# A change to a kernel

A Trainium2 kernel in raw Bass. Each change is traced through the code before it is run; then its result is given, and at the end why.

## The inputs

From the reference program:

~~~python
kernel_name = 'mk_xattn_ffn_d2_seqx_r4_24dd04'
~~~

The reference program's inputs, by name, type and shape:

~~~text
x: float32 [16, 256, 256]
ctx_1024: float32 [16, 120, 256]
fside_BxSxS2_0: float32 [16, 256, 120]
mask_BxS2_bf1: bool [16, 120]
L0_xattn_Wq: float32 [1024, 256]
L0_xattn_Wkv: float32 [2048, 256]
L0_xattn_Wout: float32 [256, 1024]
L0_xattn_b_out: float32 [256]
L0_ffn_Wg: float32 [8, 256]
L0_ffn_W1: float32 [8, 512, 256]
L0_ffn_W2: float32 [8, 256, 512]
L0_ffn_W3: float32 [8, 512, 256]
L1_xattn_Wq: float32 [256, 256]
L1_xattn_bq: float32 [256]
L1_xattn_Wk: float32 [256, 256]
L1_xattn_bk: float32 [256]
L1_xattn_Wv: float32 [256, 256]
L1_xattn_bv: float32 [256]
L1_xattn_beta_risk: float32 []
L1_xattn_beta_prio: float32 []
L1_xattn_beta_impl: float32 []
L1_ffn_weight: float32 [256, 256]
L1_ffn_aux_weight1: float32 [256, 256]
L1_ffn_aux_weight2: float32 [256, 256]
L1_ffn_bias: float32 [256]
~~~

## The kernel

This version passes the check below. Parts that the changes do not touch are left out, as marked.

~~~python
from contextlib import ExitStack
import concourse.bass as bass
from concourse import mybir
ALU = mybir.AluOpType
ACT = mybir.ActivationFunctionType
AX = mybir.AxisListType
F32 = mybir.dt.float32
F32R = mybir.dt.float32r
I32 = mybir.dt.int32
U32 = mybir.dt.uint32
U8 = mybir.dt.uint8
BF16 = mybir.dt.bfloat16
P = 128
B, S, D = 16, 256, 256
J = 120
H, DH = 16, 64
INNER = H * DH
TT = S // P
KD = D // P
# ... lines 20 to 22 left out
NT = B * TT
E, CAP, HID = 8, 512, 512
# ... lines 25 to 56 left out
def first_attention(nc, io, x1_dram, xn1_dram, ident, scores):
    with ExitStack() as ctx:
        def sb(name, shape, dt=F32):
            return ctx.enter_context(nc.sbuf_tensor("a_" + name, shape, dt))
        def ps(name):
            return ctx.enter_context(nc.psum_tensor("ap_" + name, [P, 512], F32))
        def sem(name):
            return ctx.enter_context(nc.semaphore("a_" + name))
# ... lines 65 to 106 left out
        w_in = [sem(f"w_in{n}") for n in range(2)]
# ... lines 108 to 148 left out
        def count(kind, b, part):
# ... lines 150 to 197 left out
        def _(pe):
# ... lines 199 to 203 left out
            def job(beta, g, n):
# ... lines 205 to 218 left out
                elif kind == "v":
# ... lines 220 to 225 left out
                    for k in range(KD):
                        cols = slice(part * 512, part * 512 + 512)
# ... lines 228 to 239 left out
                elif kind == "q":
# ... lines 241 to 246 left out
                    for m in range(2):
                        mi = 2 * part + m
                        cols = slice(mi * P, mi * P + P)
# ... lines 250 to 302 left out
            def values(b, g):
# ... lines 304 to 307 left out
                for odd in range(2):
# ... lines 309 to 312 left out
                    for hh in range(2):
                        h = HG * g + 2 * hh + odd
                        cols = slice(h * DH, h * DH + DH)
# ... lines 316 to 331 left out
        def _(act):
# ... lines 333 to 340 left out
            def job(beta, g, n):
# ... lines 342 to 365 left out
                elif kind == "x1t":
                    if b.at_least(1):
                        act.wait_ge(made["gate"], b.n)
                    nc.scalar.copy(x1t[:, :, :].rearrange("p a b -> p (a b)"), bank[:, :]).then_inc(out["x1t"], 1)
# ... lines 370 to 391 left out
            def block_of(beta):
                for g in range(GROUPS):
# ... lines 394 to 403 left out
                    if g == 1 and beta.shift(2).real() and beta.shift(2).at_least(2):
# ... lines 405 to 407 left out
                        nc.scalar.copy(ctxh[c.par][:, :, :], ctxt[c.par][:, :, :]).then_inc(ctx_hi, 1)
            pipeline(act, block_of)
        @block.gpsimd
        def _(pool):
# ... lines 412 to 417 left out
            def shift(b, g):
                n = nth(b, g)
                for odd in range(2):
                    pool.wait_ge(maxed, 2 * n + odd + 1)
                    ap = prob[g % 4][:, odd, :, :]
                    nc.gpsimd.tensor_tensor(ap, ap, negmax[g % 2][:, odd, :].unsqueeze(2).to_broadcast([P, TT * 2, J]),
                                            ALU.add).then_inc(shifted, 1)
            def normalise(b, g):
                n = nth(b, g)
                pool.wait_ge(inverted, n + 1)
                for odd in range(2):
                    ap = prob[g % 4][:, odd, :, :]
                    nc.gpsimd.tensor_tensor(ap, ap, rden[g % 2][:, odd, :].unsqueeze(2).to_broadcast([P, TT * 2, J]),
                                            ALU.mult).then_inc(normed, 1)
# ... lines 432 to 447 left out
        def _(dve):
            def lower(out_ap, whole, hi, signal):
                return nc.vector.tensor_tensor(out_ap, whole, hi.bitcast(F32), ALU.subtract).then_inc(signal, 1)
            def statistics(which, b, src):
# ... lines 452 to 460 left out
                nc.vector.tensor_scalar(var[which][:, :], mv[which][:, :, 1], EPS, None, ALU.add).then_inc(var_done[which], 1)
# ... lines 462 to 475 left out
            nc.vector.tensor_scalar(bias[:, :, :].rearrange("p b j -> p (b j)"), mask8[:, :], -NEG, NEG, ALU.mult, ALU.add).then_inc(bias_set, 1)
# ... lines 477 to 487 left out
            def job(beta, g, n):
# ... lines 489 to 497 left out
                elif kind == "v":
                    dve.wait_ge(v_hi, 2 * b.n + part + 1)
                    cols = slice(part * 512, part * 512 + 512)
                    lower(vl[p][:, cols], bank[0:J, :], vh[p][:, cols], out["v"])
                elif kind == "y":
# ... lines 503 to 506 left out
                    nc.vector.tensor_tensor(x1[p][:, :, :], bank[:, :].rearrange("p (t c) -> p t c", t=TT),
                                            xres[p][:, :, :], ALU.add).then_inc(out["y"], 1)
                    dve.wait_ge(out["y"], b.n + 1)
                    nc.vector.tensor_tensor(x1[p][:, :, :], x1[p][:, :, :],
                                            bout[:, :].unsqueeze(1).to_broadcast([P, TT, D]), ALU.add).then_inc(x1_done, 1)
                    dve.wait_ge(x1_done, b.n + 1)
                    statistics(1, b, x1[p])
                else:
                    dve.wait_ge(made["gate"], b.n + 1)
                    nc.vector.tensor_copy(scores[:, :, bass.ds(TT * b.n, TT)].rearrange("p e t -> p t e"),
                                          bank[:, 0:TT * E].rearrange("p (t e) -> p t e", t=TT)).then_inc(out["gate"], 1)
            def add_bias(b, g):
# ... lines 519 to 521 left out
                for odd in range(2):
# ... lines 523 to 525 left out
                    nc.vector.tensor_tensor(prob[g % 4][:, odd, :, :], sim_ps[odd][:, 0:4 * J].rearrange("p (a j) -> p a j", j=J),
                                            bias[:, bass.ds(b.n, 1), :].to_broadcast([P, 4, J]), ALU.add).then_inc(biased, 1)
            def maxima(b, g):
                n = nth(b, g)
                for odd in range(2):
# ... lines 531 to 533 left out
                    nc.vector.tensor_reduce(negmax[g % 2][:, odd, :], prob[g % 4][:, odd, :, :], AX.X, ALU.max,
                                            negate=True).then_inc(maxed, 1)
            def sums(b, g):
# ... lines 537 to 540 left out
                nc.vector.tensor_reduce(den[g % 2][:, :, :], prob[g % 4][:, :, :, :], AX.X, ALU.add).then_inc(summed, 1)
# ... lines 542 to 556 left out
            def block_of(beta):
                for g in range(GROUPS):
# ... lines 559 to 581 left out
                        if c.at_least(2):
                            split_context(c)
                    if g == 3 and d.real():
                        if d.at_least(2):
                            dve.wait_ge(xn1_stored[d.par], 16 * d.turn)
# ... lines 587 to 593 stand in the diff
            return ctx.enter_context(nc.sbuf_tensor("r_" + name, shape, dt))
        def ps(name):
            return ctx.enter_context(nc.psum_tensor("rp_" + name, [P, 512], F32))
        def sem(name):
            return ctx.enter_context(nc.semaphore("r_" + name))
# ... lines 599 to 610 stand in the diff
        need = sb("need", [P, E])
        total = sb("total", wide)
        rank = sb("rank", wide)
        chosen = sb("chosen", wide, BF16)
        place = sb("place", wide)
        pmax, pneg = sb("pmax", [P, E]), sb("pneg", [P, E])
        grown = sb("grown", wide)
# ... lines 618 to 625 stand in the diff
        wv_t = sb("wv_t", [P, KD, D])
        w_t, a1_n, a2_n = sb("w_t", [P, KD, D]), sb("a1_n", [P, KD, D]), sb("a2_n", [P, KD, D])
        wa_t = sb("wa_t", [P, KD, D])
# ... lines 629 to 635 stand in the diff
        ctxt = [sb(f"ctxt{n}", [P, KD, J]) for n in range(2)]
        cnt_ps = [ps("cnt0"), ps("cnt1")]
        sum_ps = ps("sum")
        fold_ps = ps("fold")
        m_ps = [ps("m0"), ps("m1")]
# ... lines 641 to 648 stand in the diff
        slots_stored = sem("slots_stored")
        ctx_in = [sem(f"ctx_in{n}") for n in range(2)]
        folded, fold_read, bc_set = sem("folded"), sem("fold_read"), sem("bc_set")
        m_made, m_read, v_made, v_read = sem("m_made"), sem("m_read"), sem("v_made"), sem("v_read")
        block = ctx.enter_context(nc.Block())
        @block.sync
        def _(sp):
            for dst, name in ((wq_n, "wq1"), (wk_n, "wk1"), (wv_t, "wv1t"), (w_t, "ffwt"), (a1_n, "ffa1"), (a2_n, "ffa2")):
                sp.dma_start(dst[:, :, :], io[name]).then_inc(w_in, 16)
            sp.dma_start(bq[:, :], io["bq"]).then_inc(w_in, 16)
            sp.dma_start(bk[:, :], io["bk"]).then_inc(w_in, 16)
            sp.dma_start(bv[:, :], io["bv"].rearrange("(a c) -> a c", a=1)).then_inc(w_in, 16)
            for n in range(2):
                sp.dma_start(ctxt[n][:, :, :], io["ctxt"][n]).then_inc(ctx_in[n], 16)
            with sp.Fori(1, B // 2) as i:
                for c in range(2):
                    sp.wait_ge(v_made, 2 * i + (c - 1))
                    sp.dma_start(ctxt[c][:, :, :], io["ctxt"][2 * i + c]).then_inc(ctx_in[c], 16)
            sp.wait_ge(slot_set, E + 1)
            sp.dma_start(slots_dram.rearrange("e (a b) -> a e b", a=32), slot[:, :, :]).then_inc(slots_stored, 16)
            sp.wait_ge(slots_stored, 16)
        @block.gpsimd
        def _(pool):
            pool.memset(ones[:, :], 1.0).then_inc(ones_set, 1)
            pool.memset(onesf[:, :], 1.0).then_inc(ones_set, 1)
            pool.memset(tri[:, :], 0.0).then_inc(zero_tri, 1)
# ... lines 675 to 687 stand in the diff
                if folds:
                    pe.wait_ge(fold_read, folds)
                folds += 1
                for out_ap, terms in pairs:
                    for n, (lhs, rhs) in enumerate(terms):
                        last = nc.tensor.matmul(out_ap, lhs, rhs, start=n == 0, stop=n == len(terms) - 1)
# ... lines 694 to 713 stand in the diff
                    pe.wait_ge(m_read, 2 * i + (c - 1))
                for m in range(KD):
                    for k in range(KD):
                        nc.tensor.matmul(m_ps[c][:, m * J:(m + 1) * J], gt[:, k, cols(m)], ctxt[c][:, k, :],
                                         start=k == 0, stop=k == KD - 1)
                for k in range(KD):
                    last = nc.tensor.matmul(m_ps[c][:, 2 * J:3 * J], w2b[:, k, :], ctxt[c][:, k, :], start=k == 0, stop=k == KD - 1)
                last.then_inc(m_made, 1)
            def second_values(i, c):
                if not (isinstance(i, int) and i == 0):
                    pe.wait_ge(v_read, 2 * i + (c - 1))
                nc.tensor.matmul(v_ps[c][0:J, 0:D], onesf[0:1, 0:J], bv[0:1, :], start=True, stop=False)
# ... lines 726 to 745 stand in the diff
            prefix(2, equal[:, :, :].rearrange("p e t -> p (e t)"))
            prefix(3, chosen[:, :, :].rearrange("p e t -> p (e t)"))
# ... lines 748 to 766 stand in the diff
                for m in range(KD):
                    nc.scalar.activation(keys_m[:, bass.ds(KD * b + m, 1), :].rearrange("p a j -> p (a j)"), m_ps[c][:, m * J:(m + 1) * J], ACT.Identity, bias=u[:, m:m + 1])
                nc.scalar.activation(keys_bias[:, bass.ds(b, 1), :].rearrange("p a j -> p (a j)"), m_ps[c][:, 2 * J:3 * J], ACT.Identity, scale=D ** -0.5,
                                     bias=s0[:, 0:1]).then_inc(m_read, 1)
                act.wait_ge(v_made, 2 * i + (c + 1))
                nc.scalar.copy(values[:, bass.ds(b, 1), :].rearrange("p a j -> p (a j)"), v_ps[c][0:J, 0:D]).then_inc(v_read, 1)
            with act.Fori(0, B // 2) as i:
# ... lines 774 to 778 left out
        def _(dve):
            V = nc.vector
            done = [0]
            def then(ins):
# ... lines 783 to 837 stand in the diff
                then(V.tensor_copy(total[:, :, :].rearrange("p e t -> p (e t)"), cnt_ps[1][:, 0:E * NT]))
                then(V.tensor_tensor_scan(dst[:, :, :].rearrange("p e t -> p (e t)"), keep[:, :, :].rearrange("p e t -> p (e t)"),
                                          total[:, :, :].rearrange("p e t -> p (e t)"), 0.0, ALU.mult, ALU.add))
# ... lines 841 to 847 stand in the diff
            V.tensor_tensor(chosen[:, :, :], rank[:, :, :], over[:, :, :], ALU.add).then_inc(over_set, 1)
# ... lines 849 to 855 stand in the diff
            then(V.tensor_copy(total[:, :, :].bitcast(I32), place[:, :, :]))
# ... lines 857 to 868 stand in the diff
            def read_slots(e):
                dve.wait_ge(gathered, e + 1)
                V.tensor_copy(slotf[:, e, :, :].rearrange("p a b -> p (a b)"), v_ps[e % 2][0:32, 0:32]).then_inc(slot_set, 1)
# ... lines 872 to 884 stand in the diff
            dve.wait_ge(slot_set, E)
            V.scalar_tensor_tensor(out=slot[:, :, :], in0=slotf[:, :, 0, :], scalar=float(P), in1=slotf[:, :, 1, :],
                                   op0=ALU.mult, op1=ALU.add).then_inc(slot_set, 1)
def expert_loop(eng, body):
    for c in range(2):
        body(0, c)
    with eng.Fori(1, E // 2 - 1) as i:
# ... lines 892 to 895 left out
def experts(nc, io, x1_dram, xn1_dram, slots_dram, ident, expert_max, expert_inv):
    QT = CAP // P
    HT = HID // P
    with ExitStack() as ctx:
        def sb(name, shape, dt=F32):
            return ctx.enter_context(nc.sbuf_tensor("e_" + name, shape, dt))
        def ps(name):
            return ctx.enter_context(nc.psum_tensor("ep_" + name, [P, 512], F32))
        def sem(name):
            return ctx.enter_context(nc.semaphore("e_" + name))
# ... lines 906 to 909 left out
        slots = sb("slots", [P, E, QT], U32)
        xg = [sb(f"xg{n}", [P, QT, D]) for n in range(2)]
        xgh = sb("xgh", [P, KD, CAP], F32R)
        xgl = sb("xgl", [P, KD, CAP], F32R)
# ... lines 914 to 918 left out
        th = [sb(f"th{n}", [P, CAP]) for n in range(2)]
        gated = [sb(f"gated{n}", [P, CAP]) for n in range(2)]
        hid = [sb(f"hid{n}", [P, CAP]) for n in range(2)]
        hh = sb("hh", [P, HT, CAP], F32R)
        hl = sb("hl", [P, HT, CAP], F32R)
# ... lines 924 to 929 left out
        w_in = [sem(f"w_in{n}") for n in range(2)]
# ... lines 931 to 939 left out
        def _(sp):
            sp.dma_start(slots[:, :, :], slots_dram.rearrange("e (p q) -> p e q", p=P)).then_inc(slots_in, 16)
            sp.dma_start(wg[:, :, :].rearrange("p e c -> p (e c)"), io["wg"].rearrange("(a e) c -> a (e c)", a=1).to_broadcast([P, E * D])).then_inc(small_in, 16)
            def load(i, c):
                sp.dma_start(wraw[c][:, :, :], io["we"][2 * i + c]).then_inc(w_in[c], 16)
            load(0, 0)
            load(0, 1)
            with sp.Fori(1, E // 2) as i:
# ... lines 948 to 951 left out
        def _(pool):
# ... lines 953 to 957 left out
            def scatter(i, c):
                e = 2 * i + c
                pool.wait_ge(y_done, e + 1)
                for q in range(QT):
                    pool.indirect_dma_start(out=x1_dram, out_offset=bass.IndirectOffsetOnAxis(ap=slots[:, e, q:q + 1], axis=0),
                                            in_=y[c][:, q, :], in_offset=None, compute_op=ALU.add).then_inc(added[c], 16)
# ... lines 964 to 978 left out
        def _(pe):
# ... lines 980 to 993 left out
            def up(i, c):
# ... lines 995 to 999 left out
                for m in range(HT):
                    if not (isinstance(e, int) and e == 0 and m < 2):
                        pe.wait_ge(hid_done, HT * e + m - 1)
                    for bank, w in ((u_ps[m % 2], 0), (g_ps[m % 2], 1)):
                        for k in range(KD):
                            cols = slice(k * HID + m * P, k * HID + (m + 1) * P)
# ... lines 1006 to 1008 left out
            def down(i, c):
# ... lines 1010 to 1012 left out
                for q in range(QT):
                    if not (isinstance(e, int) and e == 0) and q % 2 == 0:
                        pe.wait_ge(y_done, e)
                    for m in range(HT):
                        rows, cols = slice(q * P, (q + 1) * P), slice(m * D, (m + 1) * D)
# ... lines 1018 to 1031 left out
        def _(act):
            def split_weights(i, c):
                e = 2 * i + c
                act.wait_ge(w_in[c], 16 * (i + 1))
                if not (isinstance(i, int) and i == 0):
                    act.wait_ge(y_made, 2 * e - 2)
                nc.scalar.copy(wh[c][:, :, :], wraw[c][:, :, :]).then_inc(w_hi, 1)
            def leading(i, c):
                e = 2 * i + c
                for k in range(KD):
# ... lines 1042 to 1044 left out
                    nc.scalar.copy(xgh[:, k, :], t_ps[k][:, :]).then_inc(t_hi, 1)
# ... lines 1046 to 1049 left out
            def body(i, c):
# ... lines 1051 to 1053 left out
                for m in range(HT):
# ... lines 1055 to 1061 left out
                    nc.scalar.copy(hh[:, m, :], hid[m % 2][:, :]).then_inc(h_hi, 1)
# ... lines 1063 to 1078 left out
        def _(dve):
            V = nc.vector
            V.tensor_scalar(negmax[:, :], expert_max[:, :], -1.0, None, ALU.mult).then_inc(signs, 1)
            V.tensor_scalar(halfinv[:, :], expert_inv[:, :], 0.5, None, ALU.mult).then_inc(signs, 1)
            dve.wait_ge(small_in, 16)
            dve.wait_ge(signs, 2)
            def score(i, c):
# ... lines 1086 to 1089 left out
                for q in range(QT):
                    dve.wait_ge(products, QT * e + q) if not (isinstance(e, int) and e == 0 and q == 0) else None
                    V.tensor_tensor(prod[:, :], xg[c][:, q, :], wg[:, bass.ds(e, 1), :].rearrange("p a c -> p (a c)"), ALU.mult).then_inc(signs, 1)
                    dve.wait_ge(signs, QT * e + (q + 3))
                    V.tensor_reduce(gate[c][:, q:q + 1], prod[:, :], AX.X, ALU.add).then_inc(products, 1)
# ... lines 1095 to 1107 left out
            def body(i, c):
                e = 2 * i + c
                dve.wait_ge(exped, e + 1)
                V.tensor_scalar(weight[c][:, :], weight[c][:, :], halfinv[:, bass.ds(e, 1)], None, ALU.mult).then_inc(weighted, 1)
                for m in range(HT):
                    dve.wait_ge(tanh_done, HT * e + (m + 1))
                    V.scalar_tensor_tensor(out=gated[m % 2][:, :], in0=th[m % 2][:, :], scalar=1.0, in1=u_ps[m % 2][:, :],
                                           op0=ALU.add, op1=ALU.mult).then_inc(gated_done, 1)
# ... lines 1116 to 1132 left out
def second_layer(nc, io, x2_dram, out_dram, ident, second):
    _, keys_m, keys_bias, values, ffn_w = second
    SC = D ** -0.5
    with ExitStack() as ctx:
        def sb(name, shape, dt=F32):
            return ctx.enter_context(nc.sbuf_tensor("l_" + name, shape, dt))
# ... lines 1139 to 1141 left out
        def sem(name):
            sems.append(ctx.enter_context(nc.semaphore("l_" + name)))
            return sems[-1]
# ... lines 1145 to 1221 left out
        def _(pe):
# ... lines 1223 to 1231 left out
            def scores(b):
# ... lines 1233 to 1279 left out
        def _(act):
            act.wait_ge(coef_set, 2)
            def sides(b):
# ... lines 1283 to 1285 left out
                nc.scalar.mul(sided[b.c % 2][:, :, :], side[b.c % 2][:, :, :], coef[:, 0:1]).then_inc(sided_a, 1)
            def xt_copy(which, b):
# ... lines 1288 to 1290 left out
                nc.scalar.copy(xt[which][:, :, :].rearrange(flat), xt_ps[which][:, :]).then_inc(xt_out[which], 1)
            def exps(b):
# ... lines 1293 to 1295 left out
                for t in range(TT):
                    last = nc.scalar.activation(att[b.c % 2][:, t, :], att[b.c % 2][:, t, :], ACT.Exp, bias=negmax[:, t:t + 1],
                                                accum_out=den[:, t:t + 1])
                last.then_inc(exped, 1)
            def pt_copy(b):
# ... lines 1301 to 1303 left out
                nc.scalar.copy(pt[:, :], pt_ps[0:J, 0:S]).then_inc(pt_out, 1)
# ... lines 1305 to 1322 left out
        def _(pool):
# ... lines 1324 to 1328 left out
            def add_keys(b):
                pool.wait_ge(sided_a, b.n + 1)
                nc.gpsimd.tensor_tensor(sided[b.c % 2][:, :, :], sided[b.c % 2][:, :, :],
                                        keys_bias[:, bass.ds(b.n, 1), :].to_broadcast([P, TT, J]), ALU.add).then_inc(sided_b, 1)
            def finish(b):
# ... lines 1334 to 1336 left out
                nc.gpsimd.tensor_tensor(res[b.c % 2][:, :, :], pre[:, :, :], x3[b.c % 4][:, :, :], ALU.add).then_inc(res_done, 1)
# ... lines 1338 to 1347 left out
        def _(dve):
            V = nc.vector
            dve.wait_ge(small_in, 32)
            V.tensor_tensor(coef[:, :], betas[:, 0:1], betas[:, 1:2], ALU.add).then_inc(pre_set, 1)
# ... lines 1352 to 1354 left out
            def statistics(which, b, src):
# ... lines 1356 to 1364 left out
                V.tensor_scalar(var[which][:, :], mv[which][:, :, 1], EPS, None, ALU.add).then_inc(var_done[which], 1)
# ... lines 1366 to 1373 left out
            def add_side(b):
# ... lines 1375 to 1378 left out
                V.scalar_tensor_tensor(out=att[b.c % 2][:, :, :], in0=sim_ps[:, 0:TT * J].rearrange("p (t j) -> p t j", t=TT), scalar=SC,
                                       in1=sided[b.c % 2][:, :, :], op0=ALU.mult, op1=ALU.add).then_inc(att_done, 1)
# ... lines 1381 to 1383 left out
                V.tensor_reduce(negmax[:, :], att[b.c % 2][:, :, :], AX.X, ALU.max, negate=True).then_inc(max_done, 1)
# ... lines 1385 to 1387 left out
            def attended(b):
# ... lines 1389 to 1392 left out
                for t in range(TT):
                    last = V.scalar_tensor_tensor(out=x3[b.c % 4][:, t, :], in0=pv_ps[:, t * D:(t + 1) * D], scalar=rden[:, t:t + 1],
                                                  in1=x2[b.c % 4][:, t, :], op0=ALU.mult, op1=ALU.add)
# ... lines 1396 to 1398 left out
            def biased(b):
# ... lines 1400 to 1402 left out
                V.tensor_tensor(pre[:, :, :], ff_ps[:, :].rearrange("p (t c) -> p t c", t=TT),
                                bias_w[:, :].unsqueeze(1).to_broadcast([P, TT, D]), ALU.add).then_inc(pre_done, 1)
# ... lines 1405 to 1428 left out
def make_identity(nc, ident):
    with nc.semaphore("identity_zero") as zeroed, nc.Block() as block:
        @block.gpsimd
        def _(pool):
            pool.memset(ident[:, :], 0.0).then_inc(zeroed, 1)
            pool.wait_ge(zeroed, 1)
            pool.affine_select(out=ident[:, :], in_=ident[:, :], compare_op=ALU.not_equal, fill=1.0, base=0,
# ... lines 1436 to 1442 left out
def layout(inputs):
# ... lines 1444 to 1446 left out
    ctx = a["ctx_1024"].transpose(0, 2, 1).reshape(B, KD, P, J).transpose(0, 2, 1, 3)
    return {
# ... lines 1449 to 1457 left out
        "bq": a["L1_xattn_bq"].reshape(KD, P).T, "bk": a["L1_xattn_bk"].reshape(KD, P).T, "bv": a["L1_xattn_bv"],
    }
def program(nc, io, out_dram):
    x1_dram = nc.dram_tensor("x1", [B * S, D], F32, kind="Internal").ap()
    xn1_dram = nc.dram_tensor("xn1", [B * S, D], F32, kind="Internal").ap()
    slots_dram = nc.dram_tensor("slot_tokens", [E, CAP], U32, kind="Internal").ap()
    with ExitStack() as ctx:
        def sb(name, shape, dt=F32):
            return ctx.enter_context(nc.sbuf_tensor(name, shape, dt))
        ident = sb("ident", [P, P])
        scores = sb("scores", [P, E, NT])
        make_identity(nc, ident)
        first_attention(nc, io, x1_dram, xn1_dram, ident, scores)
# ... lines 1471 to 1477 stand in the diff
    import numpy as np
    import concourse.bacc as bacc
    from concourse.bass_utils import run_bass_kernel_spmd
    nc = bacc.Bacc("TRN2", target_bir_lowering=False, num_devices=1)
    arrays, io = {}, {}
    for name, a in layout(inputs).items():
        a = np.ascontiguousarray(a)
        arrays[f"in_{name}"] = a
        io[name] = nc.dram_tensor(f"in_{name}", a.shape, mybir.dt.from_np(a.dtype), kind="ExternalInput").ap()
    out_dram = nc.dram_tensor("out", [B, S, D], F32, kind="ExternalOutput").ap()
    program(nc, io, out_dram)
    result = run_bass_kernel_spmd(nc, [arrays], core_ids=[0])
    return result.results[0]["out"]
~~~

## The check

Each version is built for the chip and then run in the instruction-level simulator with its race detector on. The run must end, and the outputs must be finite and agree with the reference within bounds. A version can fail by a data race, a semaphore race, a deadlock, NaN or inf, wrong values, a read of memory that it has not written, or a refusal by the build. The simulator fills memory that was never written with NaN and refuses most reads of bytes that still belong to an earlier tile. The race detector takes semaphore waits and drains, with what follows from them, as order. Queue order serves between TensorE's matmuls and transposes, except in the row-tile case below; on another engine it does not order a compute instruction's write after an earlier compute instruction's read, whatever the distance. It also counts as data races, when nothing orders them, two engines on one PSUM bank and 32-partition quadrant, reads included; two matmuls from different row tiles of one tiling mode into one bank and quadrant; and two Pool instructions in which different Q7 cores both read or both write the same 16 partitions, the cores being counted from each operand's start partition. A wait on an engine's compute instruction covers its earlier compute instructions. Most reads of SBUF or PSUM bytes last written under another tensor's name are refused, padding included.

## Change 1, to the kernel above

~~~diff
--- before.py
+++ after.py
@@ -587,7 +587,7 @@
                             dve.wait_ge(made["x1t"], d.n - 1)
                         normal(1, d, x1[d.par], xn1[d.par], xn1_done)
             pipeline(dve, block_of)
-def route(nc, io, scores, slots_dram, expert_max, expert_inv, second):
+def route(nc, io, ident, scores, slots_dram, expert_max, expert_inv, second):
     gt, keys_m, keys_bias, values, ffn_w = second
     with ExitStack() as ctx:
         def sb(name, shape, dt=F32):
@@ -599,12 +599,19 @@
         wide = [P, E, NT]
         ones = sb("ones", [P, P], BF16)
         tri = sb("tri", [P, P], BF16)
+        blocks = sb("blocks", [P, P])
         keep = sb("keep", [P, E, NT])
         iota = sb("iota", [P, 32], I32)
         row = sb("row", [P, 1], I32)
-        tile_no = sb("tile_no", [P, 32])
+        values_of = sb("values_of", [P, 32, NT], BF16)
+        tile_no = sb("tile_no", [P, NT], BF16)
         row_no = sb("row_no", [P, 1])
-        bit, cand, sign, limit, kept, key = (sb(n, [P, E], U32) for n in ("bit", "cand", "sign", "limit", "kept", "key"))
+        turned = sb("turned", [P, 2, P])
+        reached = sb("reached", [P, 2, P], BF16)
+        count2 = sb("count2", [P, 2])
+        bits = [sb(f"bits{n}", [P, 2], U32) for n in range(2)]
+        cand, flipped, back = (sb(n, [P, 2], U32) for n in ("cand", "flipped", "back"))
+        limits = sb("limits", [P, 2, P], U32)
         count = sb("count", [P, E])
         over = sb("over", wide, BF16)
         equal = sb("equal", wide, BF16)
@@ -618,8 +625,9 @@
         gsum = sb("gsum", [P, E])
         onesf = sb("onesf", [P, P])
         place_hi, place_lo = sb("place_hi", wide), sb("place_lo", wide)
-        A = [sb(f"A{n}", [P, NT, 32], BF16) for n in range(2)]
-        C = [sb(f"C{n}", [P, NT, 2, 16], BF16) for n in range(2)]
+        high, low = sb("high", wide, BF16), sb("low", wide, BF16)
+        A = [sb(f"A{n}", [P, 32, NT], BF16) for n in range(2)]
+        C = [sb(f"C{n}", [P, 2, 16, NT], BF16) for n in range(2)]
         slot = sb("slot", [32, E, 16], U32)
         slotf = sb("slotf", [32, E, 2, 16])
         wq_n, wk_n = sb("wq_n", [P, KD, D]), sb("wk_n", [P, KD, D])
@@ -629,7 +637,6 @@
         bq, bk = sb("bq", [P, KD]), sb("bk", [P, KD])
         bv = sb("bv", [1, D])
         bqb = sb("bqb", [P, KD, P])
-        w2 = sb("w2", [P, KD])
         w2b = sb("w2b", [P, KD, P])
         u = sb("u", [P, KD])
         s0 = sb("s0", [P, 1])
@@ -641,8 +648,9 @@
         v_ps = [ps("v0"), ps("v1")]
         w_in = sem("w_in")
         consts, ones_set, zero_tri, tri_set, iota_set = sem("consts"), sem("ones_set"), sem("zero_tri"), sem("tri_set"), sem("iota_set")
-        bit_set, cand_set, sign_set, limit_set = sem("bit_set"), sem("cand_set"), sem("sign_set"), sem("limit_set")
-        over_set, counted, count_set, kept_set, key_set = sem("over_set"), sem("counted"), sem("count_set"), sem("kept_set"), sem("key_set")
+        blocks_zero, blocks_set, turn_made, turn_read = sem("blocks_zero"), sem("blocks_set"), sem("turn_made"), sem("turn_read")
+        bit_set, cand_set, flip_set, back_set = sem("bit_set"), sem("cand_set"), sem("flip_set"), sem("back_set")
+        over_set, counted, limits_set = sem("over_set"), sem("counted"), sem("limits_set")
         step_done, ranked = sem("step_done"), sem("ranked")
         max_set, max_all, grown_set = sem("max_set"), sem("max_all"), sem("grown_set")
         onehot, gathered, slot_set = sem("onehot"), sem("gathered"), sem("slot_set")
@@ -675,13 +683,23 @@
             pool.wait_ge(zero_tri, 1)
             pool.affine_select(out=tri[:, :], in_=tri[:, :], compare_op=ALU.is_gt, fill=1.0, base=0,
                                pattern=[[-1, P]], channel_multiplier=1).then_inc(tri_set, 1)
+            pool.memset(blocks[:, :], 0.0).then_inc(blocks_zero, 1)
+            pool.wait_ge(blocks_zero, 1)
+            for e in range(4):
+                pool.memset(blocks[e * NT:(e + 1) * NT, e * NT:(e + 1) * NT], 1.0).then_inc(blocks_set, 1)
             pool.iota(iota[:, :], pattern=[[1, 32]], base=0, channel_multiplier=0).then_inc(iota_set, 1)
             pool.iota(row[:, :], pattern=[[0, 1]], base=0, channel_multiplier=1).then_inc(iota_set, 1)
+            pool.memset(keep[:, :, :], 1.0).then_inc(consts, 1)
+            pool.wait_ge(consts, 1)
+            pool.memset(keep[:, :, 0:1], 0.0).then_inc(consts, 1)
+            pool.wait_ge(iota_set, 2)
+            nc.gpsimd.tensor_copy(values_of[:, :, :], iota[:, :].unsqueeze(2).to_broadcast([P, 32, NT])).then_inc(consts, 1)
+            nc.gpsimd.tensor_copy(tile_no[:, :], iota[:, :]).then_inc(consts, 1)
+            nc.gpsimd.tensor_copy(row_no[:, :], row[:, :]).then_inc(consts, 1)
             pool.wait_ge(max_set, 1)
             nc.gpsimd.partition_all_reduce(expert_max[:, :], pmax[:, :], P, bass.bass_isa.ReduceOp.max).then_inc(max_all, 1)
         @block.tensor
         def _(pe):
-            pe.wait_ge(w_in, 16 * 9)
             folds = 0
             def fold(out_cols, pairs, signal=True):
                 nonlocal folds
@@ -694,20 +712,17 @@
                 last.then_inc(folded, 1)
             def cols(t):
                 return slice(t * P, (t + 1) * P)
-            fold(None, [(fold_ps[:, m * D:(m + 1) * D], [(wk_n[:, k, cols(m)], wq_n[:, k, :]) for k in range(KD)]) for m in range(KD)])
-            fold(None, [(fold_ps[:, m * D:(m + 1) * D], [(a1_n[:, k, cols(m)], w_t[:, k, :]) for k in range(KD)]) for m in range(KD)])
-            fold(None, [(fold_ps[:, m * D:(m + 1) * D], [(wa_t[:, k, cols(m)], a2_n[:, k, :]) for k in range(KD)]) for m in range(KD)])
-            pe.wait_ge(bc_set, 1)
-            fold(None, [(fold_ps[:, m:m + 1], [(wq_n[:, k, cols(m)], bk[:, k:k + 1]) for k in range(KD)]) for m in range(KD)]
-                 + [(fold_ps[:, 2 + m:3 + m], [(wk_n[:, k, cols(m)], bq[:, k:k + 1]) for k in range(KD)]) for m in range(KD)]
-                 + [(fold_ps[:, 4:5], [(bqb[:, k, :], bk[:, k:k + 1]) for k in range(KD)])])
-            pe.wait_ge(fold_read, 3)
-            pe.wait_ge(bc_set, 2)
-            pe.wait_ge(ones_set, 2)
+            def fold_squares(n):
+                lhs, rhs = ((wk_n, wq_n), (a1_n, w_t), (wa_t, a2_n))[n]
+                fold(None, [(fold_ps[:, m * D:(m + 1) * D], [(lhs[:, k, cols(m)], rhs[:, k, :]) for k in range(KD)]) for m in range(KD)])
+            def fold_columns():
+                pe.wait_ge(bc_set, 1)
+                fold(None, [(fold_ps[:, m:m + 1], [(wq_n[:, k, cols(m)], bk[:, k:k + 1]) for k in range(KD)]) for m in range(KD)]
+                     + [(fold_ps[:, 2 + m:3 + m], [(wk_n[:, k, cols(m)], bq[:, k:k + 1]) for k in range(KD)]) for m in range(KD)]
+                     + [(fold_ps[:, 4:5], [(bqb[:, k, :], bk[:, k:k + 1]) for k in range(KD)])])
             def tally(n, c):
                 pe.wait_ge(over_set, n + 1)
-                nc.tensor.matmul(cnt_ps[c % 2][:, 0:E * NT], ones[:, :], over[:, :, :].rearrange("p e t -> p (e t)"),
-                                 start=True, stop=True).then_inc(counted, 1)
+                nc.tensor.matmul(cnt_ps[c % 2][:, 0:2], blocks[:, :], count2[:, :], start=True, stop=True).then_inc(counted, 1)
             def second_keys(i, c):
                 pe.wait_ge(ctx_in[c], 16 * (i + 1))
                 if not (isinstance(i, int) and i == 0):
@@ -726,20 +741,44 @@
                 for k in range(KD):
                     last = nc.tensor.matmul(v_ps[c][0:J, 0:D], ctxt[c][:, k, :], wv_t[:, k, :], start=False, stop=k == KD - 1)
                 last.then_inc(v_made, 1)
-            def four_bits(i):
+            for h in range(2):
+                last = nc.tensor.transpose(sum_ps[:, h * P:(h + 1) * P],
+                                           scores[:, 4 * h:4 * h + 4, :].rearrange("p e t -> p (e t)"), ident[:, :])
+            last.then_inc(turn_made, 1)
+            pe.wait_ge(blocks_set, 4)
+            tally(0, 0)
+            tally(1, 1)
+            pe.wait_ge(w_in, 16 * 9)
+            fold_squares(0)
+            tally(2, 0)
+            fold_squares(1)
+            tally(3, 1)
+            fold_squares(2)
+            fold_columns()
+            pe.wait_ge(bc_set, 2)
+            pe.wait_ge(ones_set, 2)
+            def pair(i, bits):
                 for c in range(2):
-                    tally(4 * i + 2 * c, 0)
+                    if bits:
+                        tally(4 * i + (2 * c + 4), 0)
                     second_keys(i, c)
-                    tally(4 * i + (2 * c + 1), 1)
+                    if bits:
+                        tally(4 * i + (2 * c + 5), 1)
                     second_values(i, c)
-            four_bits(0)
-            with pe.Fori(1, B // 2) as i:
-                four_bits(i)
+            pair(0, True)
+            with pe.Fori(1, B // 2 - 1) as i:
+                pair(i, True)
             def prefix(n, src):
                 pe.wait_ge(over_set, 32 + n)
-                pe.wait_ge(tri_set, 1)
                 nc.tensor.matmul(cnt_ps[1][:, 0:E * NT], ones[:, :], src, start=True, stop=True)
                 nc.tensor.matmul(cnt_ps[0][:, 0:E * NT], tri[:, :], src, start=True, stop=True).then_inc(counted, 1)
+            pe.wait_ge(bc_set, 4)
+            pe.wait_ge(limits_set, 1)
+            for h in range(2):
+                last = nc.tensor.transpose(fold_ps[:, h * P:(h + 1) * P], limits[:, h, :].bitcast(F32), ident[:, :])
+            last.then_inc(counted, 1)
+            pair(B // 2 - 1, False)
+            pe.wait_ge(tri_set, 1)
             pe.wait_ge(over_set, 33)
             nc.tensor.matmul(sum_ps[:, 0:E * NT], ones[:, :], over[:, :, :].rearrange("p e t -> p (e t)"),
                              start=True, stop=True).then_inc(counted, 1)
@@ -748,19 +787,27 @@
             pe.wait_ge(grown_set, 3)
             nc.tensor.matmul(sum_ps[:, 0:E], onesf[:, :], gsum[:, :], start=True, stop=True).then_inc(counted, 1)
             for e in range(E):
-                pe.wait_ge(onehot, e + 1)
+                pe.wait_ge(onehot, 2 * e + 2)
+                if e < 2:
+                    pe.wait_ge(v_read, B)
                 if e >= 2:
                     pe.wait_ge(slot_set, e - 1)
                 for t in range(NT):
-                    last = nc.tensor.matmul(v_ps[e % 2][0:32, 0:32], A[e % 2][:, t, :],
-                                            C[e % 2][:, t, :, :].rearrange("p a b -> p (a b)"), start=t == 0, stop=t == NT - 1)
+                    last = nc.tensor.matmul(v_ps[e % 2][0:32, 0:32], A[e % 2][:, :, t],
+                                            C[e % 2][:, :, :, t].rearrange("p a b -> p (a b)"), start=t == 0, stop=t == NT - 1)
                 last.then_inc(gathered, 1)
         @block.scalar
         def _(act):
+            act.wait_ge(w_in, 16 * 9)
+            nc.scalar.copy(bqb[:, :, :], bq[:, :].unsqueeze(2).to_broadcast([P, KD, P])).then_inc(bc_set, 1)
             for n, dst in enumerate((gt, wa_t, ffn_w)):
                 act.wait_ge(folded, n + 1)
                 nc.scalar.copy(dst[:, :, :].rearrange("p a b -> p (a b)"), fold_ps[:, :]).then_inc(fold_read, 1)
-            act.wait_ge(bc_set, 2)
+            act.wait_ge(folded, 4)
+            nc.scalar.copy(w2b[:, :, :], fold_ps[:, 2:4].unsqueeze(2).to_broadcast([P, KD, P])).then_inc(bc_set, 1)
+            nc.scalar.copy(u[:, :], fold_ps[:, 0:2]).then_inc(bc_set, 1)
+            nc.scalar.mul(s0[:, :], fold_ps[:, 4:5], D ** -0.5).then_inc(bc_set, 1)
+            act.wait_ge(bc_set, 4)
             def read(i, c):
                 act.wait_ge(m_made, 2 * i + (c + 1))
                 b = 2 * i + c
@@ -783,55 +830,53 @@
                 done[0] += 1
                 ins.then_inc(step_done, 1)
                 dve.wait_ge(step_done, done[0])
-            V.memset(keep[:, :, :], 1.0).then_inc(consts, 1)
-            dve.wait_ge(consts, 1)
-            V.memset(keep[:, :, 0:1], 0.0).then_inc(consts, 1)
-            V.memset(bit[:, :], 1).then_inc(consts, 1)
-            V.memset(key[:, :], 0).then_inc(key_set, 1)
-            dve.wait_ge(iota_set, 2)
-            V.tensor_copy(tile_no[:, :], iota[:, :]).then_inc(consts, 1)
-            V.tensor_copy(row_no[:, :], row[:, :]).then_inc(consts, 1)
-            dve.wait_ge(consts, 5)
-            V.tensor_scalar(bit[:, :], bit[:, :], 31, None, ALU.logical_shift_left).then_inc(bit_set, 1)
+            V.memset(bits[1][:, :], 1).then_inc(bit_set, 1)
+            V.memset(cand[:, :], 0).then_inc(cand_set, 1)
+            dve.wait_ge(turn_made, 1)
+            V.tensor_copy(turned[:, :, :].rearrange("p h r -> p (h r)"), sum_ps[:, 0:2 * P]).then_inc(turn_read, 1)
+            dve.wait_ge(turn_read, 1)
+            def reach(n):
+                dve.wait_ge(cand_set, n + 1)
+                for h in range(2):
+                    last = V.tensor_scalar(reached[:, h, :], turned[:, h, :], cand[:, h:h + 1].bitcast(F32), 0.0,
+                                           ALU.is_ge, ALU.add, accum_out=count2[:, h:h + 1])
+                last.then_inc(over_set, 1)
+            reach(0)
+            dve.wait_ge(bit_set, 1)
+            V.tensor_scalar(bits[1][:, :], bits[1][:, :], 30, None, ALU.logical_shift_left).then_inc(bit_set, 1)
+            dve.wait_ge(counted, 1)
+            V.tensor_scalar(back[:, :], cnt_ps[0][:, 0:2], CAP - 0.5, float(1 << 31), ALU.is_lt, ALU.mult).then_inc(back_set, 1)
+            dve.wait_ge(back_set, 1)
+            V.tensor_scalar(flipped[:, :], back[:, :], 31, None, ALU.arith_shift_right).then_inc(flip_set, 1)
+            dve.wait_ge(flip_set, 1)
+            dve.wait_ge(bit_set, 2)
+            V.tensor_tensor(cand[:, :], flipped[:, :], bits[1][:, :], ALU.bitwise_xor).then_inc(cand_set, 1)
+            def one_bit(n, c):
+                now, following = bits[c % 2], bits[(c + 1) % 2]
+                reach(n)
+                V.tensor_scalar(following[:, :], now[:, :], 1, None, ALU.logical_shift_right).then_inc(bit_set, 1)
+                dve.wait_ge(bit_set, n + 2)
+                V.tensor_tensor(flipped[:, :], cand[:, :], following[:, :], ALU.bitwise_xor).then_inc(flip_set, 1)
+                dve.wait_ge(counted, n + 1)
+                V.scalar_tensor_tensor(out=back[:, :], in0=cnt_ps[c % 2][:, 0:2], scalar=CAP - 0.5, in1=now[:, :],
+                                       op0=ALU.is_lt, op1=ALU.mult).then_inc(back_set, 1)
+                dve.wait_ge(back_set, n + 1)
+                dve.wait_ge(flip_set, n + 1)
+                V.tensor_tensor(cand[:, :], flipped[:, :], back[:, :], ALU.bitwise_xor).then_inc(cand_set, 1)
+            for n in range(1, 4):
+                one_bit(n, n)
+            with dve.Fori(1, 8) as i:
+                for c in range(4):
+                    one_bit(4 * i + c, c)
+            dve.wait_ge(cand_set, 33)
+            V.tensor_copy(limits[:, :, :], cand[:, :].unsqueeze(2).to_broadcast([P, 2, P])).then_inc(limits_set, 1)
             V.tensor_reduce(pmax[:, :], scores[:, :, :], AX.X, ALU.max).then_inc(max_set, 1)
-            dve.wait_ge(w_in, 16 * 9)
-            V.tensor_copy(bqb[:, :, :], bq[:, :].unsqueeze(2).to_broadcast([P, KD, P])).then_inc(bc_set, 1)
-            dve.wait_ge(folded, 4)
-            then(V.tensor_copy(u[:, :], fold_ps[:, 0:2]))
-            then(V.tensor_scalar(s0[:, :], fold_ps[:, 4:5], D ** -0.5, None, ALU.mult))
-            then(V.tensor_copy(w2[:, :], fold_ps[:, 2:4]))
-            V.tensor_copy(w2b[:, :, :], w2[:, :].unsqueeze(2).to_broadcast([P, KD, P])).then_inc(bc_set, 1)
-            def one_bit(n, c):
-                dve.wait_ge(key_set, n + 1)
-                dve.wait_ge(bit_set, n + 1)
-                V.tensor_tensor(cand[:, :], key[:, :], bit[:, :], ALU.bitwise_or).then_inc(cand_set, 1)
-                dve.wait_ge(cand_set, n + 1)
-                V.tensor_scalar(sign[:, :], cand[:, :], 31, 0xFFFFFFFF, ALU.arith_shift_right, ALU.bitwise_xor).then_inc(sign_set, 1)
-                dve.wait_ge(sign_set, n + 1)
-                V.scalar_tensor_tensor(out=limit[:, :], in0=sign[:, :], scalar=0x80000000, in1=cand[:, :],
-                                       op0=ALU.bitwise_or, op1=ALU.bitwise_xor).then_inc(limit_set, 1)
-                dve.wait_ge(limit_set, n + 1)
-                V.tensor_tensor(over[:, :, :], scores[:, :, :], limit[:, :].bitcast(F32).unsqueeze(2).to_broadcast(wide),
-                                ALU.is_ge).then_inc(over_set, 1)
-                dve.wait_ge(counted, n + 1)
-                V.tensor_reduce(count[:, :], cnt_ps[c][:, 0:E * NT].rearrange("p (e t) -> p e t", e=E), AX.X, ALU.add).then_inc(count_set, 1)
-                dve.wait_ge(count_set, n + 1)
-                V.scalar_tensor_tensor(out=kept[:, :], in0=count[:, :], scalar=CAP - 0.5, in1=bit[:, :],
-                                       op0=ALU.is_gt, op1=ALU.mult).then_inc(kept_set, 1)
-                dve.wait_ge(kept_set, n + 1)
-                V.tensor_tensor(key[:, :], key[:, :], kept[:, :], ALU.bitwise_or).then_inc(key_set, 1)
-                V.tensor_scalar(bit[:, :], bit[:, :], 1, None, ALU.logical_shift_right).then_inc(bit_set, 1)
-            with dve.Fori(0, 8) as i:
-                for c in range(4):
-                    one_bit(4 * i + c, c % 2)
-            dve.wait_ge(key_set, 33)
-            then(V.tensor_scalar(sign[:, :], key[:, :], 31, 0xFFFFFFFF, ALU.arith_shift_right, ALU.bitwise_xor))
-            then(V.scalar_tensor_tensor(out=limit[:, :], in0=sign[:, :], scalar=0x80000000, in1=key[:, :],
-                                        op0=ALU.bitwise_or, op1=ALU.bitwise_xor))
-            least = limit[:, :].bitcast(F32).unsqueeze(2).to_broadcast(wide)
+            dve.wait_ge(counted, 33)
+            least = fold_ps[:, 0:E * NT].rearrange("p (e t) -> p e t", e=E)
             V.tensor_tensor(over[:, :, :], scores[:, :, :], least, ALU.is_gt).then_inc(over_set, 1)
             V.tensor_tensor(equal[:, :, :], scores[:, :, :], least, ALU.is_equal).then_inc(over_set, 1)
-            dve.wait_ge(counted, 33)
+            dve.wait_ge(consts, 5)
+            dve.wait_ge(counted, 34)
             then(V.tensor_reduce(count[:, :], sum_ps[:, 0:E * NT].rearrange("p (e t) -> p e t", e=E), AX.X, ALU.add))
             then(V.tensor_scalar(need[:, :], count[:, :], -1.0, float(CAP), ALU.mult, ALU.add))
             def up_to(dst):
@@ -841,7 +886,7 @@
                 then(V.tensor_tensor(dst[:, :, :], dst[:, :, :], total[:, :, :], ALU.subtract))
                 then(V.tensor_tensor(dst[:, :, :].rearrange("p e t -> p (e t)"), cnt_ps[0][:, 0:E * NT],
                                      dst[:, :, :].rearrange("p e t -> p (e t)"), ALU.add))
-            dve.wait_ge(counted, 34)
+            dve.wait_ge(counted, 35)
             up_to(rank)
             then(V.tensor_tensor(rank[:, :, :], rank[:, :, :], need[:, :].unsqueeze(2).to_broadcast(wide), ALU.is_le))
             then(V.tensor_tensor(rank[:, :, :], rank[:, :, :], equal[:, :, :], ALU.mult))
@@ -849,7 +894,7 @@
             dve.wait_ge(max_all, 1)
             V.tensor_tensor(grown[:, :, :], scores[:, :, :], expert_max[:, :].unsqueeze(2).to_broadcast(wide),
                             ALU.subtract).then_inc(grown_set, 1)
-            dve.wait_ge(counted, 35)
+            dve.wait_ge(counted, 36)
             up_to(place)
             then(V.tensor_tensor(place[:, :, :], place[:, :, :], chosen[:, :, :], ALU.mult))
             then(V.tensor_scalar(place[:, :, :], place[:, :, :], -1.0, None, ALU.add))
@@ -857,12 +902,12 @@
             V.tensor_scalar(place_lo[:, :, :].bitcast(I32), total[:, :, :].bitcast(I32), 15, None, ALU.bitwise_and).then_inc(ranked, 1)
             V.tensor_scalar(place_hi[:, :, :].bitcast(I32), total[:, :, :].bitcast(I32), 4, None, ALU.arith_shift_right).then_inc(ranked, 1)
             dve.wait_ge(ranked, 2)
-            V.tensor_copy(rank[:, :, :], place_lo[:, :, :].bitcast(I32)).then_inc(ranked, 1)
-            V.tensor_copy(place[:, :, :], place_hi[:, :, :].bitcast(I32)).then_inc(ranked, 1)
+            V.tensor_copy(low[:, :, :], place_lo[:, :, :].bitcast(I32)).then_inc(ranked, 1)
+            V.tensor_copy(high[:, :, :], place_hi[:, :, :].bitcast(I32)).then_inc(ranked, 1)
             dve.wait_ge(grown_set, 2)
             then(V.tensor_tensor(grown[:, :, :], grown[:, :, :], chosen[:, :, :], ALU.mult))
             V.tensor_reduce(gsum[:, :], grown[:, :, :], AX.X, ALU.add).then_inc(grown_set, 1)
-            dve.wait_ge(counted, 36)
+            dve.wait_ge(counted, 37)
             then(V.tensor_copy(count[:, :], sum_ps[:, 0:E]))
             V.reciprocal(expert_inv[:, :], count[:, :])
             dve.wait_ge(ranked, 4)
@@ -872,13 +917,13 @@
             for e in range(E):
                 if e >= 2:
                     dve.wait_ge(gathered, e - 1)
-                then(V.tensor_tensor(A[e % 2][:, :, :], place[:, e, :].unsqueeze(2).to_broadcast([P, NT, 32]),
-                                     tile_no[:, :].unsqueeze(1).to_broadcast([P, NT, 32]), ALU.is_equal))
-                then(V.tensor_tensor(C[e % 2][:, :, 1, :], rank[:, e, :].unsqueeze(2).to_broadcast([P, NT, 16]),
-                                     tile_no[:, 0:16].unsqueeze(1).to_broadcast([P, NT, 16]), ALU.is_equal))
-                then(V.tensor_tensor(C[e % 2][:, :, 0, :], C[e % 2][:, :, 1, :],
-                                     tile_no[:, :].unsqueeze(2).to_broadcast([P, NT, 16]), ALU.mult))
-                V.tensor_scalar(C[e % 2][:, :, 1, :], C[e % 2][:, :, 1, :], row_no[:, 0:1], None, ALU.mult).then_inc(onehot, 1)
+                then(V.tensor_tensor(C[e % 2][:, 1, :, :], low[:, e, :].unsqueeze(1).to_broadcast([P, 16, NT]),
+                                     values_of[:, 0:16, :], ALU.is_equal))
+                V.tensor_tensor(A[e % 2][:, :, :], high[:, e, :].unsqueeze(1).to_broadcast([P, 32, NT]),
+                                values_of[:, :, :], ALU.is_equal).then_inc(onehot, 1)
+                then(V.tensor_tensor(C[e % 2][:, 0, :, :], C[e % 2][:, 1, :, :],
+                                     tile_no[:, :].unsqueeze(1).to_broadcast([P, 16, NT]), ALU.mult))
+                V.tensor_scalar(C[e % 2][:, 1, :, :], C[e % 2][:, 1, :, :], row_no[:, 0:1], None, ALU.mult).then_inc(onehot, 1)
                 if e >= 1:
                     read_slots(e - 1)
             read_slots(E - 1)
@@ -1471,7 +1516,7 @@
         expert_max, expert_inv = sb("expert_max", [P, E]), sb("expert_inv", [P, E])
         second = (sb("second_fold", [P, KD, D]), sb("second_keys", [P, B * KD, J]), sb("second_bias", [P, B, J]),
                   sb("second_values", [J, B, D]), sb("second_ffn", [P, KD, D]))
-        route(nc, io, scores, slots_dram, expert_max, expert_inv, second)
+        route(nc, io, ident, scores, slots_dram, expert_max, expert_inv, second)
         experts(nc, io, x1_dram, xn1_dram, slots_dram, ident, expert_max, expert_inv)
         second_layer(nc, io, x1_dram, out_dram, ident, second)
 def kernel(**inputs):
~~~

### Trace

1. Hunks in order.
- `route` takes `ident`.
- New SBUF names `blocks`, `values_of`, `turned`, `reached`, `count2`, `bits`, `cand`, `flipped`, `back`, `limits`, `high`, `low`; `A` and `C` put NT last; `w2` goes.
- New semaphores `blocks_zero`, `blocks_set`, `turn_made`, `turn_read`, `flip_set`, `back_set`, `limits_set`.
- Pool: `blocks` memsets; the `keep`, `values_of`, `tile_no`, `row_no` writes move here (`consts`).
- PE: `w_in` wait moves; folds become functions; `tally` is `blocks` × `count2` into `cnt_ps[c][:, 0:2]`.
- PE: transposes into `sum_ps` and `fold_ps`; tallies re-indexed; the last pair moves after the loop.
- PE gather: `onehot` 2e+2, `v_read` B, strided operands.
- ACT: `bqb`, `w2b`, `u`, `s0` writes (`bc_set` 1 to 4).
- DVE: new bit search; `least` read from `fold_ps`; `counted` waits rise by one; new one-hot layout.
- The caller passes `ident`.

2. Do the four diagonal memsets race on Pool? NT = 16·2 = 32, so `blocks[e * NT:(e + 1) * NT, ...]` starts at partitions 0, 32, 64, 96, each 32 partitions long.
- With cores counted from the operand's start partition, the zero memset of `blocks[:, :]` has core k writing partitions 16k to 16k+15.
- The diagonal memset e = 1 has cores 0 and 1 writing partitions 32 to 63, which the zero memset wrote with cores 2 and 3. `pool.wait_ge(blocks_zero, 1)` stands between, so this pair is ordered, and likewise e = 2 and 3.
- The four diagonal memsets touch disjoint partition groups, so they share no 16 partitions.
- Later Pool instructions write `iota`, `row` and `keep` from partition 0, without waiting on `blocks_set`. The iota's cores 2 and 3 write partitions 32 to 63 of another tensor, while memset e = 1 writes those partitions with cores 0 and 1. The check's rule counts "two Pool instructions in which different Q7 cores both read or both write the same 16 partitions", with no condition on bytes, just as its PSUM rule ignores columns.

3. Is that pair ordered? The Pool sequence is: four memsets `.then_inc(blocks_set, 1)`, then `pool.iota(iota[:, :], ...)` directly. Pool never waits on `blocks_set`; only PE does.
- The Trainium skill, GPSIMD Engine Reference, states that consecutive Pool instructions are not a barrier between Q7 cores: a core starts the next instruction as soon as its own share is finished.
- Memset e = 1 (cores 0, 1 on partitions 32 to 63) and the iota (cores 2, 3 on partitions 32 to 63) are both writes by different cores on the same 16-partition groups, with nothing between them. The same holds for e = 2 and e = 3.
- The first wait after them is `pool.wait_ge(consts, 1)`, three instructions too late. `blocks_zero` covers only the `tri` select and the zero memset.
- The pair is unordered on every schedule and meets the stated race rule.

4. PE tallies against `over_set` and `counted`. The direct calls are 0 to 3. `pair(i, True)` for i = 0 to 6 gives 4i+4 to 4i+7, that is 4 to 31, with banks 0, 1, 0, 1. DVE `reach(0)` plus `one_bit` 1 to 31 give 32 increments, reading bank `c % 2` = n % 2.
- Tally n+2 rewrites the bank of n after `over_set` n+3, which covers the earlier DVE read in `one_bit(n)`.
- `reach(n+1)` overwrites `count2` after `counted` ≥ n+1 has been waited.
- `counted`: 32 tallies, transposes 33, `sum_ps` 34, prefixes 35 and 36, `gsum` 37. All DVE waits agree.

5. DVE counters. `bit_set`: memset 1, shift 2, `one_bit(n)` brings it to n+2, as waited. `back_set`, `flip_set` reach n+1. `cand_set` ends at 1+1+31 = 33.
- The write to `cand` after `reach` reads it is covered by `counted` n+1, and by `back_set`.
- `following` is written at step n after `cand_set` n+1, which covers step n−1's reads.
- `one_bit(1)` writes `flipped` after the same wait. `bits[0]` is first written in `one_bit(1)` and read after `bit_set` 3.

6. Can PE and ACT deadlock? `fold_squares(1)` waits `fold_read` 1, which ACT gives after `folded` 1. `fold_columns` waits `bc_set` 1 and `fold_read` 3. ACT's `bqb` copy needs only `w_in`. Tallies depend on DVE, whose search depends only on tallies and on PE's opening transposes (`turn_made`). No cycle forms.

7. `fold_ps` bank. ACT's last reads raise `bc_set` to 4; PE waits `bc_set, 4` before the `limits` transposes. DVE reads `least` after `counted` 33, when ACT is long done and PE writes other banks. `sum_ps` is rewritten after `over_set` 33, which covers the `turned` copy. Both banks are closed. `w2b` is ready at `bc_set` 2, as PE waits.

8. `v_ps` and the gather. `pe.wait_ge(v_read, B)` covers ACT's last read before slots are written there. `onehot` takes two increments per expert from one engine, and 2e+2 is the last. The write to `C[:, 1]` follows a `then` on its reader. `consts` totals 5 and DVE waits for 5 before using `keep`; `values_of` is among them.

9. Values. Partition 32·e' + t of `turned[:, h]` holds expert 4h+e', and `blocks` sums over the 32 tiles.
- At the first step, with `cand` = 0: a count of at least 512 gives `back` 0, `flipped` 0, `cand` 0x40000000. Otherwise `back` = 0x80000000, `flipped` all ones, `cand` = 0xBFFFFFFF, about −2.0.
- Later steps compute cand ^ following ^ (now if too few). For a negative pattern and too few: bit 30 becomes set, bit 29 cleared, a more negative value, which is the right direction. With enough, clearing bit 29 moves toward zero, also right.
- At n = 31, `now` = 1 and `following` = 0, which ends the search.
- A positive candidate 0x60000000 is finite; NaN patterns need every exponent bit kept, which finite scores do not give. Negative candidates always have one high bit cleared until the mantissa is reached.
- Indices up to 31 and −1 are exact in bf16, and so are row numbers up to 127.

10. Build legality. The transposes are fp32 with 128 contiguous columns (4·32). Whether `arith_shift_right` on U32 extends the sign, and whether the builder accepts `accum_out` beside a bf16 output, the Trainium skill does not say; neither bears on step 3. SBUF growth is a few KiB. The first transpose reads `scores` and `ident` across a block boundary whose closing lines are left out.

11. Weighing. The counters, banks and arithmetic close on printed lines. The one open place is step 3: partition-offset Pool memsets followed directly by full-width Pool writes, unordered on every schedule and met at the start of `route`, before any value fault could show. Doubt remains over whether the rule applies across different tensors. The forecast is a data race on the Pool engine.

Verdict before the run: it fails with a data race (chance of passing: 36 in 100).

### Result

The version failed with a data race.

~~~text
RaceCondition: Serialization hazard (Pool instruction with Q7 core 0 writing SBUF partitions 32-47 then Pool instruction with Q7 core 2 writing SBUF partitions 32-47): the earlier instruction is Pool instruction #304 and engine Pool is only synchronized with Pool instructions through #302 when the current instruction issues; two Q7 cores both reading, or both writing, the same 16 SBUF partitions at the same time can corrupt data and hang the Pool engine (seen on trn2 hardware). Make the Pool engine wait for the earlier instruction's completion before it issues the current one.
Earlier instruction:
I-5595 :  PL Memset out=[dt.float32@r_blocks_set+4128:[[128, 32], [1, 32]]] mode=Const constant=1065353216  update:S[r_blocks_set]++1
Current instruction:
I-5598 :  PL Iota out=[dt.int32@r_iota_set:[[32, 128], [1, 32]]] pattern=[[1, 32]] base=0 channel_multiplier=0  update:S[r_iota_set]++1
~~~

## Trying a fix

Step 3 found it: #304 is memset e = 1 (offset 4128, core 0), `iota` the current instruction (core 2), both on partitions 32-47. Pool must wait for `blocks_set` 4. The closing three copies likewise reach `partition_all_reduce` unwaited; the moved `iota_set` order needs `consts` 5.

~~~diff
--- before.py
+++ after.py
@@ -688,4 +688,5 @@
             for e in range(4):
                 pool.memset(blocks[e * NT:(e + 1) * NT, e * NT:(e + 1) * NT], 1.0).then_inc(blocks_set, 1)
+            pool.wait_ge(blocks_set, 4)
             pool.iota(iota[:, :], pattern=[[1, 32]], base=0, channel_multiplier=0).then_inc(iota_set, 1)
             pool.iota(row[:, :], pattern=[[0, 1]], base=0, channel_multiplier=1).then_inc(iota_set, 1)
@@ -697,4 +698,5 @@
             nc.gpsimd.tensor_copy(tile_no[:, :], iota[:, :]).then_inc(consts, 1)
             nc.gpsimd.tensor_copy(row_no[:, :], row[:, :]).then_inc(consts, 1)
+            pool.wait_ge(consts, 5)
             pool.wait_ge(max_set, 1)
             nc.gpsimd.partition_all_reduce(expert_max[:, :], pmax[:, :], P, bass.bass_isa.ReduceOp.max).then_inc(max_all, 1)
~~~

The four memsets alone raise `blocks_set` to 4, so `iota` issues after all of them. Pool's two memsets of `keep` and three copies alone raise `consts` to 5, so the second wait is reachable too. Neither wait depends on another engine, so no cycle forms. The remaining risk is a second fault hidden behind an early one: the bit search, the U32 shift, or the strided gather. The counters recounted agree, which favours a pass. Chance of passing: 77 in 100.

The patched version passed the check.

The run confirms that `pool.wait_ge(blocks_set, 4)` cures the reported race in the simulator, though the patched version was not run on a chip. The cause's "needs `consts` 5" is not shown: the message names no pair with the three copies, whose operands start at partition 0. It is added order that no message or printed line is shown to need. No further place shows in the printed lines.

## Why change 1 failed

The rule that decides the case comes from the check and the message: two Q7 cores must not both read, or both write, the same 16 partitions unordered, even in different tensors, and the cores are counted from each operand's start partition. Before the change the same iota was safe, since no printed Pool write ahead of it starts above partition 0. The message reports the corruption and the possible Pool hang as seen on trn2 hardware.

The trace in hindsight. The forecast was right. Steps 2 and 3 decided it and hold: the pair is the one reported, and "Pool never waits on `blocks_set`" is the gap that the first added wait fills. Step 1 lists `cand` among the new SBUF names, while the kernel before the change already has it as [P, E]; it also says that the write of `values_of` moves to Pool, while that tensor and its write are new. Step 3's list of what `blocks_zero` covers leaves out the earlier Pool memsets. The message settles step 11's doubt: the rule applies across tensors, here `blocks` and `iota`. The patched version keeps every line of the change and passes, so step 10's doubt on `accum_out` closes for the build and the simulator. Step 10's first read of `scores` and `ident` rested on left-out lines. The trace named no second fault, and the run showed none.

To carry over. When a change adds a Pool instruction whose operand starts above partition 0, count the Q7 cores from each operand's start partition. Check that a Pool wait that covers the earlier instruction's completion, or an explicit Pool drain, stands between it and any earlier or later Pool instruction in which a different core writes the 16 partitions that it writes, or reads the 16 that it reads, even in another tensor.
